# A change to a kernel

A Trainium2 kernel in raw Bass. Each change is traced through the code before it is run; then its result is given, and at the end why.

## The inputs

From the reference program:

~~~python
kernel_name = 'mk_seq_preln_d1_jaxref_r4_5c32e5'
_drawn_inputs = setup_inputs
def setup_inputs(seed: int=0):
    np.random.seed(seed)
    _w = jnp.asarray
    def _L0_attn_setup():
        import jax, jax.numpy as jnp
        import numpy as np
        B, T, D, C = (4, 2048, 256, 64)
        key = jax.random.key(seed)
        k1, k2, k3 = jax.random.split(key, 3)
        out = jax.random.normal(k1, (B, T, D), jnp.float32)
        W_write = jax.random.normal(k2, (D, D), jnp.float32) / np.float32(np.sqrt(D))
        W_read = jax.random.normal(k3, (D, D), jnp.float32) / np.float32(np.sqrt(D))
        decay = jnp.float32(4.6)
        log_alpha = jnp.log(jnp.float32(0.03))
        return {'out': out, 'W_write': W_write, 'W_read': W_read, 'decay': decay, 'log_alpha': log_alpha}
    _L0_attn_in = _L0_attn_setup()
    def _L0_ffn_setup():
        import jax, jax.numpy as jnp
        import numpy as np
        HID = 256
        INTER = 1024
        RDIM = 128
        HEADS = 4
        NUM_EXPERTS = 4096
        NUM_KEYS = 128
        TOPK = 8
        B, T = (2, 512)
        key = jax.random.key(seed)
        ks = jax.random.split(key, 8)
        s = lambda fan_in: 1.0 / np.sqrt(fan_in)
        return {'hidden_states': jax.random.normal(ks[0], (B, T, HID), jnp.float32), 'Wq': jax.random.normal(ks[1], (HEADS * RDIM, HID), jnp.float32) * s(HID), 'keys': jax.random.normal(ks[2], (HEADS, NUM_KEYS, 2, RDIM // 2), jnp.float32) * s(RDIM // 2), 'down_embed': jax.random.normal(ks[3], (NUM_EXPERTS, HID), jnp.float32) * 0.02, 'up_embed': jax.random.normal(ks[4], (NUM_EXPERTS, HID), jnp.float32) * 0.02, 'Wg': jax.random.normal(ks[5], (INTER, HID), jnp.float32) * s(HID), 'Wu': jax.random.normal(ks[6], (INTER, HID), jnp.float32) * s(HID), 'Wd': jax.random.normal(ks[7], (HID, INTER), jnp.float32) * s(INTER)}
    _L0_ffn_in = _L0_ffn_setup()
    _d = {'L0_attn_out': _L0_attn_in['out'], 'L0_attn_W_write': _L0_attn_in['W_write'], 'L0_attn_W_read': _L0_attn_in['W_read'], 'L0_attn_decay': _L0_attn_in['decay'], 'L0_attn_log_alpha': _L0_attn_in['log_alpha'], 'L0_ffn_Wq': _L0_ffn_in['Wq'], 'L0_ffn_keys': _L0_ffn_in['keys'], 'L0_ffn_down_embed': _L0_ffn_in['down_embed'], 'L0_ffn_up_embed': _L0_ffn_in['up_embed'], 'L0_ffn_Wg': _L0_ffn_in['Wg'], 'L0_ffn_Wu': _L0_ffn_in['Wu'], 'L0_ffn_Wd': _L0_ffn_in['Wd']}
    _x0 = _d['L0_attn_out']
    _d['L0_attn_out'] = jax.random.normal(jax.random.fold_in(jax.random.key(seed), 1), (8, 512, 256), dtype=_x0.dtype)
    del _x0
    return _d
def setup_inputs(seed=0):
    import zlib
    import numpy as np
    out = dict(_drawn_inputs(seed))
    spreads = {}
    factors = {'L0_ffn_Wq': 8.0, 'L0_ffn_keys': 8.0, 'L0_ffn_down_embed': 8.0, 'L0_ffn_up_embed': 8.0}
    for name, (base, spread) in spreads.items():
        noise = np.random.default_rng([zlib.crc32(name.encode()), seed]).standard_normal(out[name].shape)
        drawn = base * np.exp(spread * noise) if base else spread * noise
        out[name] = jnp.asarray(drawn.astype(out[name].dtype))
    for name, factor in factors.items():
        out[name] = (out[name] * factor).astype(out[name].dtype)
    return out
~~~

## The kernel

This version passes the check below. Parts that the changes do not touch are left out, as marked.

~~~python
from contextlib import ExitStack
import concourse.bass as bass
from concourse import mybir
ALU = mybir.AluOpType
ACT = mybir.ActivationFunctionType
F32, F16, I32, U32 = mybir.dt.float32, mybir.dt.float16, mybir.dt.int32, mybir.dt.uint32
AX_X = mybir.AxisListType.X
P = 128
NB, T, D = 8, 512, 256
NQ = T // P
KC = D // P
INTER, NIC = 1024, 1024 // P
HEADS, NK, TOPK, HALF = 4, 128, 8, 64
# ... lines 14 to 17 left out
TQ = TH // NQ
EPS = 1e-5
X_SCALE = 2.0 ** 10
W_SCALE = 2.0 ** 14
P_SCALE = 2.0 ** 12
RSQRT_SEED = 0x5F3759DF
# ... lines 24 to 32 stand in the diff
                 ident_d, diffs_d, causal_d, iota_d, rank_d, qmask_d, x2_d, tab_d, x1_d, out):
    ctx = ExitStack()
    with ctx:
        ARENA = 36520
        X1_AT = NQ * D + KC * (T + 2) + NQ * D + NQ * T - P * 6 + T + KC * D
        SECOND = X1_AT + NQ * D + 16 * P + 2 * NI * TH + 5 * 4 * D
        arena = ctx.enter_context(nc.sbuf_tensor("arena", [P, ARENA], F32))
        embs = ctx.enter_context(nc.sbuf_tensor("embs", [P, 2 * KC * NE], F32))
# ... lines 41 to 47 left out
        def sem(name):
            if name not in sems:
                sems[name] = ctx.enter_context(nc.semaphore(name))
            return sems[name]
# ... lines 52 to 61 left out
        parts = embs[:, :].bitcast(F16).rearrange("p (m s c) -> p m s c", m=NPIECE, s=2)
        def down_w(s, k, i):
            n = PIECE // P
            return parts[:, k * (NPIECE // 4) + i // n, s, (i % n) * P:(i % n + 1) * P]
        def up_w(s, i):
            n = PIECE // D
            return parts[:, NPIECE // 2 + i // n, s, (i % n) * D:(i % n + 1) * D]
        e = Region(embs)
        raw_gu = e.take(2 * KC * INTER)
        raw_wd = e.take(NIC * D)
# ... lines 72 to 79 left out
        xin = a.take(NQ * D).rearrange("p (q d) -> p q d", q=NQ)
# ... lines 81 to 83 left out
        xhat = arena[:, a.at:a.at + NQ * D].rearrange("p (q d) -> p q d", q=NQ)
# ... lines 85 to 87 left out
        x1 = a.take(NQ * D).rearrange("p (q d) -> p q d", q=NQ)
        kf_s = a.take(2 * KC * 2 * HEADS * NK, F16).rearrange("p (s k n) -> p s k n", s=2, k=KC)
        wgu_s = a.take(4 * KC * INTER, F16).rearrange("p (s g k n) -> p s g k n", s=2, g=2, k=KC)
        sim = a.take(NQ * 8 * NK).rearrange("p (q g k) -> p q g k", q=NQ, g=8)
        wd_s = a.take(2 * NIC * D, F16).rearrange("p (s c d) -> p s c d", s=2, c=NIC)
        x1k = a.take(NQ * D).rearrange("p (q d) -> p q d", q=NQ)
        x2s = a.take(2 * KC * T, F16).rearrange("p (s k t) -> p s k t", s=2, k=KC)
        h_s = a.take(2 * NIC * T, F16).rearrange("p (s c t) -> p s c t", s=2, c=NIC)
        gate = a.take(2 * T).rearrange("p (n t) -> p n t", n=2)
        h32 = a.take(2 * T).rearrange("p (n t) -> p n t", n=2)
        scaled = a.take(2 * PIECE).rearrange("p (n c) -> p n c", n=2)
        stats = a.take(NQ * 6).rearrange("p (q n) -> p q n", q=NQ)
        mv = a.take(NQ * 2).rearrange("p (q n) -> p q n", q=NQ)
        ve, nh, r0, r1, r2 = (a.take(NQ) for _ in range(5))
# ... lines 102 to 108 left out
        rank_of = [a.take(NQ * PAIRS, U32) for _ in range(2)]
        topf = a.take(2 * NQ * HEADS * TOPK).rearrange("p (g c r) -> p g c r", g=2, r=8)
        hit = [a.take(NQ * PAIRS * 8).rearrange("p (g k r) -> p g k r", k=8, r=8) for _ in range(2)]
# ... lines 112 to 152 left out
        def _(sp):
            def load_x(b):
                sp.dma_start(xin, at(x_q, b).rearrange("o t q d -> (o t) q d")).then_inc(sem("x_in"), 16)
            load_x(0)
            for dst, src in ((ident[:, :], ident_d), (ww_sb, wwrite.rearrange("(k p) d -> p k d", p=P)),
# ... lines 158 to 160 left out
                sp.dma_start(dst, src).then_inc(sem("const_in"), 16)
# ... lines 162 to 169 left out
            def store_x2(b):
                sp.wait_ge(sem("x2_lo"), 2 * b + 2)
# ... lines 172 to 175 left out
            def store_table(b):
                sp.wait_ge(sem("tab_ij"), b + 1)
                sp.wait_ge(sem("tab_lo"), b + 1)
# ... lines 179 to 183 left out
            def sequence(b, first=False, last=False):
                if not first:
                    store_table(b - 1)
                if not last:
                    prefetch(b + 1)
                store_x2(b + 1)
                store_rows(b)
# ... lines 191 to 196 left out
            sequence(0, first=True)
            with sp.Fori(1, NB - 2) as b:
                sequence(b)
            sequence(NB - 2, last=True)
            sp.wait_ge(sem("t2_full"), 2 * NB)
            sp.wait_ge(sem("x1"), 2 * NB)
            sp.wait_ge(sem("x2_out"), 16 * NB)
            sp.wait_ge(sem("tab_out"), 2 * 16 * (NB - 2))
            def load_tile(b, h):
                src = x2_d[bass.ds(b, 1)].rearrange("o p s k (q t) -> (o p) (s k q) t", q=NQ)[:, :, h * TQ:(h + 1) * TQ]
                sp.dma_start(x2_sb[:, h].rearrange("p s k (q t) -> p (s k q) t", q=NQ), src).then_inc(sem(f"x2_in{h}"), 16)
# ... lines 208 to 217 left out
                    sp.dma_start(rows(out, b, h, q), fin[(q % 2) * TQ:(q % 2 + 1) * TQ, h, q // 2]).then_inc(sem(f"stored{h}"), 16)
            for h in range(2):
                load_tab(0, h)
                load_tile(0, h)
            store_table(NB - 2)
# ... lines 223 to 230 stand in the diff
            sp.wait_ge(sem("tab_out"), 2 * 16 * NB)
            with sp.Fori(0, NB - 1) as b:
                sp.wait_ge(sem("a_built"), 8 * b + 4)
                sp.wait_ge(sem("b_built"), 8 * b + 4)
                load_tab(b + 1, 0)
# ... lines 236 to 251 left out
        def _(pe):
# ... lines 253 to 266 left out
            def transpose_rows(src, b, k, ready, full):
                pe.wait_ge(sem(ready), b + 1)
                for kc in range(KC):
                    bank_free(kc, b, k)
                    for q in range(NQ):
                        last = pe.transpose(bank[kc][:, q * P:(q + 1) * P], src[:, q, kc * P:(kc + 1) * P], ident[:, :])
                    last.then_inc(sem(full), 1)
            def t1(b):
                transpose_rows(xhat, b, 0, "xhat", "t1_full")
# ... lines 276 to 303 left out
            def similarities(b):
                pe.wait_ge(sem("x2_lo"), 2 * b + 2)
# ... lines 306 to 326 left out
            def mlp_down(b):
                for n in range(2):
                    pe.wait_ge(sem(f"sim_free{n}"), (6 - n) * b + 5 - n)
                    for q in (2 * n, 2 * n + 1):
                        last = three(bank[2 + n][:, (q % 2) * D:(q % 2 + 1) * D],
                                     lambda s, k: h_s[:, s, k, q * P:(q + 1) * P],
                                     lambda s, k: wd_s[:, s, k, :], ks=NIC,
                                     each=(lambda k: pe.wait_ge(sem("h_lo"), NIC * b + k + 1)) if q == 0 else None)
                    last.then_inc(sem("down_full"), 1)
            def table_t(b, n, bank_sem, uses):
                pe.wait_ge(sem("indices"), b + 1)
# ... lines 338 to 380 left out
            def sequence(b, first=False, last=False):
                similarities(b)
                if not last:
                    t1(b + 1)
                if first:
                    pe.wait_ge(sem("mlp_lo"), 3)
                mlp_up(b, 0)
                mlp_up(b, 1)
                if not first:
                    table_t(b - 1, 2, "sim_free0", 6 * b + NQ)
                if not last:
                    values_scores(b + 1)
                mlp_up(b, 2)
                if not last:
                    reads(b + 1)
                for c in range(3, NIC):
                    mlp_up(b, c)
                if not last:
                    t2(b + 1)
                else:
                    for n in range(2):
                        pe.wait_ge(sem(f"att_free{n}"), 6 * NB)
                    for g in range(8):
                        scatter(0, 0, g)
                mlp_down(b)
            def tile(b, h, rest, table_at=None):
                for s in range(16):
# ... lines 408 to 413 left out
                    if table_at == s:
                        table_t(NB - 1, 6, "mlp_free1", 4 * NB)
                if table_at is not None:
                    pe.wait_ge(sem("tab_ij"), NB)
                    pe.wait_ge(sem("tab_lo"), NB)
            sequence(0, first=True)
            with pe.Fori(1, NB - 1) as b:
                sequence(b)
            sequence(NB - 1, last=True)
            for s in range(8, 16):
# ... lines 424 to 437 stand in the diff
            with pe.Fori(1, NB - 1) as b:
                tile(b, 0, 2)
                tile(b, 1, 2)
            tile(NB - 1, 0, 1)
            tile(NB - 1, 1, 0)
        @block.scalar
        def _(act):
            def copy(dst, src, scale=1.0):
                return act.activation(dst, src, ACT.Copy, scale=scale)
# ... lines 447 to 453 left out
            copy(wc.rearrange("p k d -> p (k d)"), bank[0][:, :], col(ALPHA)).then_inc(sem("wc"), 1)
            act.wait_ge(sem("scal_chain"), 4)
            act.activation(decay_tab, diffs, ACT.Exp, scale=col(LOGG)).then_inc(sem("act_scal"), 1)
            def xT_out(b):
                for k in range(KC):
                    act.wait_ge(sem("t1_full"), 2 * b + k + 1)
                    copy(xT[:, k, 1:1 + T], bank[k][:, :]).then_inc(sem("xT"), 1)
                    act.wait_ge(sem("xT"), 2 * b + k + 1)
                    act.sem_inc(sem(f"att_free{k}"), 1)
            def v_out(b):
                for n in range(2):
                    act.wait_ge(sem("v_full"), 2 * b + n + 1)
                    copy(v_sb[:, 2 * n:2 * n + 2].rearrange("p q d -> p (q d)"), bank[n][:, :]).then_inc(sem("v"), 1)
# ... lines 467 to 473 left out
            def sim_out(b, q):
                for n in range(2):
# ... lines 476 to 478 left out
                    copy(sim[:, q, 4 * n:4 * n + 4].rearrange("p g k -> p (g k)"), bank[2 + n][:, :],
                         col(SIM_OUT)).then_inc(sem("sim"), 1)
                    act.wait_ge(sem("sim"), 8 * b + 2 * q + n + 1)
                    act.sem_inc(sem(f"sim_free{n}"), 1)
            def silu_gate(b, c):
                act.wait_ge(sem("gu_full"), NIC * b + c + 1)
                act.wait_ge(sem(f"mlp_free{c % 2}"), 4 * b + c // 2)
                act.activation(gate[:, c % 2], bank[4 + 2 * (c % 2)][:, :], ACT.Silu, scale=col(GATE_IN)).then_inc(sem("gate"), 1)
            def h_hi(b, c):
                act.wait_ge(sem("h32"), NIC * b + c + 1)
                act.wait_ge(sem("down_full"), 2 * b)
                copy(h_s[:, 0, c], h32[:, c % 2]).then_inc(sem("h_hi"), 1)
# ... lines 491 to 501 left out
            for k in range(4):
                copy(kf32[:, k * 512:(k + 1) * 512], bank[4 + k][:, :]).then_inc(sem("kf32"), 1)
# ... lines 504 to 508 left out
            copy(kp, kf32, col(ws + KF)).then_inc(sem("w_hi"), 1)
            copy(gp, raw_gu[:, 0:KC * INTER], col(ws + WG)).then_inc(sem("w_hi"), 1)
            copy(up_, raw_gu[:, KC * INTER:], col(ws + WU)).then_inc(sem("u_hi"), 1)
            act.wait_ge(sem("u_hi"), 1)
            copy(raw_gu[:, KC * INTER:], raw_gu[:, KC * INTER:], col(ws + WU)).then_inc(sem("u_hi"), 1)
            x2_hi(0)
            copy(dp, raw_wd, col(ws + WD_)).then_inc(sem("d_hi"), 1)
            act.wait_ge(sem("d_hi"), 1)
            copy(raw_wd, raw_wd, col(ws + WD_)).then_inc(sem("d_hi"), 1)
            def sequence(b, first=False, last=False):
                pieces = list(SPLITS.get(b, ())) if isinstance(b, int) else []
                if not first:
                    exp_scores(b - 1)
                for q in range(NQ):
                    sim_out(b, q)
                if not last:
                    xT_out(b + 1)
                silu_gate(b, 0)
                silu_gate(b, 1)
                h_hi(b, 0)
                if not first:
# ... lines 530 to 535 stand in the diff
                    if pieces:
                        emb_high(pieces.pop(0))
                    silu_gate(b, c)
                    h_hi(b, c - 1)
                h_hi(b, NIC - 1)
                if not last:
                    x2_hi(b + 1)
                for m in pieces:
# ... lines 544 to 553 stand in the diff
                act.activation(silu_z[:, s % 2], bank[2 + s % 2][:, :], ACT.Silu, scale=col(Z_IN)).then_inc(sem(f"z_free{s % 2}"), 1)
            def g_hi(b, h, s):
                act.wait_ge(sem(f"s_free{s % 2}"), 16 * b + 8 * h + s // 2 + 1)
                if not (isinstance(b, int) and b == h == s == 0):
                    act.wait_ge(sem("up"), 32 * b + 16 * h + s - 1)
                copy(g_s[:, s % 2, 0].rearrange("p i t -> p (i t)"), g32[:, s % 2]).then_inc(sem("g_hi"), 1)
            def p_out(b, h, s):
                act.wait_ge(sem("p_full"), 32 * b + 16 * h + s + 1)
                if s == 0 and not (isinstance(b, int) and b == h == 0):
# ... lines 563 to 565 left out
            def tile(b, h, rest, table_at=None):
                for s in range(16):
# ... lines 568 to 575 left out
                    if table_at == s + 1:
                        exp_scores(NB - 1)
                    if table_at == s:
                        tab_hi(NB - 1, 6)
            sequence(0, first=True)
            with act.Fori(1, MAX_SEQ[1]) as b:
                sequence(b)
            for b in range(MAX_SEQ[1], NB):
                sequence(b, last=(b == NB - 1))
            act.wait_ge(sem("gu_full"), NIC * NB)
            act.wait_ge(sem("topped"), NQ * NB)
            for s in range(16):
# ... lines 588 to 595 stand in the diff
            p_out(0, 1, 1)
            g_hi(0, 0, 0)
            tile(0, 0, 2, table_at=TABLE_AT)
            tile(0, 1, 2)
            with act.Fori(1, NB - 1) as b:
                tile(b, 0, 2)
# ... lines 602 to 605 left out
        def _(dve):
# ... lines 607 to 613 left out
            def split(dst, src, scale, hi):
                return dve.scalar_tensor_tensor(dst, src, scale, hi, ALU.mult, ALU.subtract)
            def step_past():
                dve.sem_inc(sem("dve_steps"), 1)
            def rsqrt(link):
                link(dve.tensor_scalar(ve, mv[:, :, 1], EPS, None, ALU.add))
                link(dve.tensor_scalar(nh, ve, -0.5, None, ALU.mult))
                link(dve.tensor_scalar(r0.bitcast(I32), ve.bitcast(I32), 1, None, ALU.arith_shift_right))
                link(dve.tensor_scalar(r1.bitcast(I32), r0.bitcast(I32), -1.0, float(RSQRT_SEED), ALU.mult, ALU.add))
                r = r1
                for _ in range(3):
                    link(dve.tensor_tensor(r0, r, r, ALU.mult))
                    link(dve.tensor_tensor(r0, r0, nh, ALU.mult))
                    o = r2 if r is r1 else r1
# ... lines 628 to 634 stand in the diff
                step_past()
# ... lines 636 to 642 stand in the diff
                last.then_inc(sem(done), 1)
            LN_LINKS = 2 + 4 + 9
            def ln1(b):
                link = chained("ln1_chain", LN_LINKS * b)
# ... lines 647 to 653 stand in the diff
                dve.wait_ge(sem("t1_full"), 2 * b + 2)
                for s in range(NQ):
                    dve.wait_ge(sem("s_full"), NQ * b + s + 1)
                    dve.tensor_tensor(att[s], bank[s % 2][:, 0:T - P * s], decay_tab[:, 0:T - P * s], ALU.mult).then_inc(sem("masked"), 1)
                    dve.wait_ge(sem("masked"), NQ * b + s + 1)
                    dve.sem_inc(sem(f"att_free{s % 2}"), 1)
            def add_reads(b):
                dve.wait_ge(sem("xsum"), b + 1)
                dve.wait_ge(sem("x2n"), b)
                dve.wait_ge(sem("x1_kept"), b)
                for n in range(2):
                    dve.wait_ge(sem("r_full"), 2 * b + n + 1)
                    dve.tensor_tensor(x1[:, 2 * n:2 * n + 2].rearrange("p q d -> p (q d)"), bank[n][:, :],
                                      xin[:, 2 * n:2 * n + 2].rearrange("p q d -> p (q d)"), ALU.add).then_inc(sem("x1"), 1)
# ... lines 668 to 677 stand in the diff
                    dve.wait_ge(sem("x2_hi"), 2 * b + k + 1)
# ... lines 679 to 685 stand in the diff
                    dve.wait_ge(sem("esub"), b)
                dve.wait_ge(sem("sim"), 8 * b + 2 * q + 2)
                step_past()
                for g in range(8):
                    last = dve.max(top[:, g // 4, q, g % 4], sim[:, q, g])
                last.then_inc(sem("top_chain"), 1)
# ... lines 692 to 697 stand in the diff
                last.then_inc(sem("top_chain"), 1)
                dve.wait_ge(sem("top_chain"), 5 * (NQ * b + q) + 3)
                step_past()
                for h in range(HEADS):
                    last = dve.max(best[:, q, h], comb[:, h].rearrange("p a b -> p (a b)"))
                last.then_inc(sem("top_chain"), 1)
                dve.wait_ge(sem("top_chain"), 5 * (NQ * b + q) + 4)
                step_past()
                for h in range(HEADS):
                    last = dve.max_index(besti[:, (q * HEADS + h) * 8:(q * HEADS + h) * 8 + 8], best[:, q, h],
                                         comb[:, h].rearrange("p a b -> p (a b)"))
# ... lines 709 to 714 stand in the diff
                dve.tensor_scalar(rank_of[0], besti, 3, None, ALU.logical_shift_right)
                dve.tensor_scalar(rank_of[1], besti, 7, None, ALU.bitwise_and).then_inc(sem("ranks"), 1)
                dve.wait_ge(sem("ranks"), b + 1)
                for g in range(2):
                    dve.tensor_tensor(hit[g], rank_of[g].rearrange("p (g k) -> p g k", k=8).unsqueeze(3).to_broadcast([P, NQ * HEADS, 8, 8]),
                                      rank[:, :].unsqueeze(1).unsqueeze(1).to_broadcast([P, NQ * HEADS, 8, 8]),
                                      ALU.is_equal).then_inc(sem("hit"), 1)
                dve.tensor_copy(topf, topi.rearrange("p g q h r -> p g (q h) r")).then_inc(sem("hit"), 1)
                bq = best.rearrange("p q h k -> p (q h) k")
                dve.tensor_tensor(esub.rearrange("p (g k) -> p g k", k=8), bq, bq[:, :, 0:1].to_broadcast([P, NQ * HEADS, 8]),
                                  ALU.subtract).then_inc(sem("esub"), 1)
            def indices(b):
                dve.wait_ge(sem("picks"), b + 1)
                dve.wait_ge(sem("tab_full"), b)
                dve.wait_ge(sem("indices"), b)
                dve.tensor_scalar(past, pick[0], float(NI), float(P - 1), ALU.is_ge, ALU.mult).then_inc(sem("past"), 1)
                dve.tensor_scalar(table[:, 0], pick[0], float(NI - 1), None, ALU.min)
                dve.wait_ge(sem("past"), b + 1)
                dve.tensor_tensor(table[:, 1], pick[1], past, ALU.max).then_inc(sem("indices"), 1)
            def softmax(b):
                link = chained("softmax_chain", 2 * b)
                dve.wait_ge(sem("exped"), b + 1)
                dve.wait_ge(sem("tab_full"), b)
                e3 = esub.rearrange("p (g k) -> p g k", k=8)
                link(dve.tensor_reduce(esum, e3, AX_X, ALU.add))
                link(dve.reciprocal(esum, esum))
                dve.tensor_tensor(table[:, 2, :].rearrange("p (g k) -> p g k", k=8), e3,
                                  esum.unsqueeze(2).to_broadcast([P, NQ * HEADS, 8]), ALU.mult).then_inc(sem("probs"), 1)
            def hidden(b, c):
                dve.wait_ge(sem("gate"), NIC * b + c + 1)
                dve.wait_ge(sem("h_lo"), NIC * b + max(c - 1, 0))
                dve.scalar_tensor_tensor(h32[:, c % 2], bank[5 + 2 * (c % 2)][:, :], col(H_SCALE), gate[:, c % 2],
# ... lines 747 to 756 stand in the diff
                    if q % 2:
                        dve.wait_ge(sem("x1m"), NQ * b + q + 1)
                        dve.sem_inc(sem(f"sim_free{q // 2}"), 1)
            def tab_lo(b, n):
                dve.wait_ge(sem("tab_hi"), b + 1)
                dve.wait_ge(sem("tab_ij"), b + 1)
                split(tab16[:, 3], bank[n][:, 2 * P:3 * P].rearrange("p (h t) -> p h t", h=2), P_SCALE,
                      tab16[:, 2]).then_inc(sem("tab_lo"), 1)
                dve.wait_ge(sem("tab_lo"), b + 1)
                if n == 2:
                    dve.sem_inc(sem("sim_free0"), 1)
# ... lines 768 to 773 left out
            ln1(0)
            dve.wait_ge(sem("act_scal"), 2)
            dve.wait_ge(sem("scal_chain"), 3)
            dve.scalar_tensor_tensor(col(LOGG), col(POS), -1.0, col(LNN), ALU.mult, ALU.subtract).then_inc(sem("scal_chain"), 1)
# ... lines 778 to 786 left out
            def scales(first, n, link):
                link(dve.tensor_scalar(col(mxr + first, n), col(mxr + first, n), 1e-30, None, ALU.max))
                link(dve.tensor_scalar(col(pw + first, n).bitcast(I32), col(mxr + first, n).bitcast(I32), EXPONENT, None, ALU.bitwise_and))
                link(dve.reciprocal(col(rp + first, n), col(pw + first, n)))
                link(dve.tensor_scalar(col(ws + first, n), col(rp + first, n), W_SCALE, None, ALU.mult))
# ... lines 792 to 800 left out
            masks(0)
            (kh, gh, _, _), (kl, gl, _, _) = weight_parts(0), weight_parts(1)
            dve.wait_ge(sem("w_hi"), 1)
            split(kl, kf32, col(ws + KF), kh).then_inc(sem("kf_lo"), 1)
            add_reads(0)
            ln2(0)
            x2_lo(0)
# ... lines 808 to 816 stand in the diff
                dve.tensor_reduce(col(58), raw_emb[:, bass.ds((b - MAX_SEQ[0]) * LOOK, LOOK)], AX_X, ALU.max,
                                  apply_absolute_value=True).then_inc(sem("looked"), 1)
                dve.wait_ge(sem("looked"), b)
                dve.tensor_tensor(col(mx + DN), col(mx + DN), col(58), ALU.max).then_inc(sem("mx_chain"), 1)
            def emb_scales():
                link = chained("scale2_chain")
                dve.wait_ge(sem("e_maxed"), 1)
                scales(DN, 2, link)
                link(dve.tensor_scalar(col(Z_IN), col(pw + DN), 1.0 / (X_SCALE * W_SCALE), None, ALU.mult))
                link(dve.tensor_scalar(col(PROB), col(rp + DN), 16 / P_SCALE, None, ALU.mult))
# ... lines 827 to 846 stand in the diff
                    dve.wait_ge(sem("sim_free0"), NQ)
# ... lines 848 to 889 stand in the diff
                    dve.wait_ge(sem("g_lo"), 32 * b + 16 * h + s - 1)
                if s == 0:
                    for n in range(2):
                        dve.wait_ge(sem(f"p_free{n}"), 16 * b + 8 * h + 8)
                dve.tensor_tensor(g32[:, s % 2].rearrange("p (i q t) -> p i q t", i=2, q=NQ),
# ... lines 895 to 900 left out
            def g_lo(b, h, s):
                dve.wait_ge(sem("g_hi"), 32 * b + 16 * h + s + 1)
                dve.tensor_tensor(g_s[:, s % 2, 1].rearrange("p i t -> p (i t)"), g32[:, s % 2],
                                  g_s[:, s % 2, 0].rearrange("p i t -> p (i t)"), ALU.subtract).then_inc(sem("g_lo"), 1)
            def build_a(b, h, c, step):
                tab = tab_sb[:, h]
                t0 = 16 * c
                if isinstance(b, int) and b == h == c == step == 0:
                    dve.wait_ge(sem("t2_full"), 2 * NB)
                    dve.wait_ge(sem("x1_kept"), NB)
                if step == 0:
                    dve.wait_ge(sem(f"tab_in{h}"), 16 * b + 16)
                    dve.wait_ge(sem("hit_p"), 2 * (8 * b + 4 * h + c))
                    dve.tensor_tensor(hit_i, iota[:, 0:NI].unsqueeze(1).to_broadcast([P, 16, NI]),
                                      tab[:, 0, t0:t0 + 16].unsqueeze(2).to_broadcast([P, 16, NI]), ALU.is_equal).then_inc(sem("hit_i"), 1)
                elif step == 1:
                    dve.wait_ge(sem("hit_i"), 8 * b + 4 * h + c + 1)
                    dve.wait_ge(sem("a_built"), 8 * b + 4 * h + c)
                    for m in range(2):
                        dve.tensor_tensor(hit_p[:, m], hit_i, tab[:, 2 + m, t0:t0 + 16].unsqueeze(2).to_broadcast([P, 16, NI]),
                                          ALU.mult).then_inc(sem("hit_p"), 1)
                else:
                    m = step - 2
                    dve.wait_ge(sem("hit_p"), 2 * (8 * b + 4 * h + c + 1))
                    if m == 0 and not (isinstance(b, int) and b == 0 and h == 0 and c < 2):
                        dve.wait_ge(sem("p_full"), 4 * (8 * b + 4 * h + c - 1))
                    for q in range(NQ):
                        last = dve.tensor_scalar(a_sb[:, c % 2, m, :, q, :], hit_p[:, m], qmask[:, q:q + 1], None, ALU.mult)
                    if m == 1:
                        last.then_inc(sem("a_built"), 1)
                        dve.wait_ge(sem("b_differ"), 8 * b + 4 * h + c + 1)
                        dve.tensor_scalar(b_sb[:, c % 2], b_sb[:, c % 2], 0.0, None, ALU.is_equal).then_inc(sem("b_built"), 1)
# ... lines 933 to 941 left out
            def tile(b, h, rest, table_at=None):
                for s in range(16):
                    n, m = divmod(s + 22, 16)
                    if n <= rest:
                        build_a(*after(b, h, n), m // 4, m % 4)
                    n, m = divmod(s + 1, 16)
                    if n <= rest:
                        g_lo(*after(b, h, n), m)
                    n, m = divmod(s + 2, 16)
                    if n <= rest:
# ... lines 952 to 957 stand in the diff
                    if table_at == s:
                        tab_lo(NB - 1, 6)
            def prev(b, h):
                if h == 1:
                    finish(b, 0)
                elif isinstance(b, int) and b == 0:
                    pass
                else:
                    finish(b - 1, 1)
            sequence(0, first=True)
            with dve.Fori(1, MAX_SEQ[1]) as b:
# ... lines 969 to 982 stand in the diff
            tile(0, 0, 2, table_at=TABLE_AT)
            tile(0, 1, 2)
            with dve.Fori(1, NB - 1) as b:
                tile(b, 0, 2)
                tile(b, 1, 2)
# ... lines 988 to 991 left out
        def _(pool):
            MAX = bass.bass_isa.ReduceOp.max
            pool.wait_ge(sem("xhat"), 1)
            pool.tensor_tensor(xin, xin, xhat, ALU.add).then_inc(sem("xsum"), 1)
            pool.wait_ge(sem("w_max"), 4)
            pool.partition_all_reduce(col(mxr, 4), col(mx, 4), P, MAX).then_inc(sem("w_maxed"), 1)
            _, _, uh, dh = weight_parts(0)
            _, _, ul, dl = weight_parts(1)
            pool.wait_ge(sem("u_hi"), 2)
            pool.tensor_tensor(ul, raw_gu[:, KC * INTER:], uh, ALU.subtract).then_inc(sem("mlp_lo"), 1)
            pool.wait_ge(sem("d_hi"), 2)
            pool.tensor_tensor(dl, raw_wd, dh, ALU.subtract).then_inc(sem("mlp_lo"), 1)
            def residual(b):
                pool.wait_ge(sem("xhat"), b + 1)
                pool.tensor_tensor(xin, xin, xhat, ALU.add).then_inc(sem("xsum"), 1)
            def keep(b):
                pool.wait_ge(sem("x1"), 2 * b + 2)
                pool.wait_ge(sem("x1m"), NQ * b)
                pool.sem_inc(sem("pool_steps"), 1)
                pool.tensor_copy(x1k, x1).then_inc(sem("x1_kept"), 1)
            def h_lo(b, c):
                pool.wait_ge(sem("h_hi"), NIC * b + c + 1)
                pool.tensor_tensor(h_s[:, 1, c], h32[:, c % 2], h_s[:, 0, c], ALU.subtract).then_inc(sem("h_lo"), 1)
            def select(b, g):
                if g == 0:
                    pool.wait_ge(sem("hit"), 3 * b + 3)
                    pool.wait_ge(sem("indices"), b)
# ... lines 1019 to 1022 left out
                    pool.wait_ge(sem("sel_chain"), SEL * b + n[0])
                link(pool.tensor_tensor(hit2, hit[g], topf[:, g].unsqueeze(2).to_broadcast([P, NQ * HEADS, 8, 8]), ALU.mult))
                link(pool.tensor_tensor(hit[g][:, :, :, 0:4], hit2[:, :, :, 0:4], hit2[:, :, :, 4:8], ALU.add))
                link(pool.tensor_tensor(hit2[:, :, :, 0:2], hit[g][:, :, :, 0:2], hit[g][:, :, :, 2:4], ALU.add))
                link(pool.tensor_tensor(pick[g].rearrange("p (g k) -> p g k", k=8), hit2[:, :, :, 0], hit2[:, :, :, 1], ALU.add))
                if g == 1:
# ... lines 1029 to 1041 stand in the diff
                else:
                    differ_b(0, 0, 0)
                for c in range(NIC):
# ... lines 1045 to 1054 stand in the diff
            def differ_b(b, h, c):
                if c == 0:
                    pool.wait_ge(sem(f"tab_in{h}"), 16 * b + 16)
                if isinstance(b, int) and b == 0 and h == 0 and c < 2:
                    pool.wait_ge(sem("sim_full"), 8 * NB)
                else:
                    pool.wait_ge(sem("p_full"), 4 * (8 * b + 4 * h + c - 1))
                pool.tensor_tensor(b_sb[:, c % 2], iota[:, :].unsqueeze(1).to_broadcast([P, 16, P]),
                                   tab_sb[:, h, 1, 16 * c:16 * c + 16].unsqueeze(2).to_broadcast([P, 16, P]),
                                   ALU.subtract).then_inc(sem("b_differ"), 1)
            sequence(0)
            with pool.Fori(1, MAX_SEQ[1]) as b:
                sequence(b)
# ... lines 1068 to 1071 left out
            for b in range(MAX_SEQ[1], NB):
                sequence(b, last=(b == NB - 1))
# ... lines 1074 to 1125 left out
~~~

## The check

Each version is built for the chip and then run in the instruction-level simulator with its race detector on. The run must end, and the outputs must be finite and agree with the reference within bounds. A version can fail by a data race, a semaphore race, a deadlock, NaN or inf, wrong values, a read of memory that it has not written, or a refusal by the build. The simulator fills memory that was never written with NaN and refuses most reads of bytes that still belong to an earlier tile.

## Change 1, to the kernel above

~~~diff
--- before.py
+++ after.py
@@ -24,9 +24,10 @@
 EXPONENT = 0x7F800000
 PIECE = 1024
 NPIECE = 2 * KC * NE // PIECE
-TABLE_AT = 8
+TABLE_AT = 12
+RANKS_BEFORE = 8
 MAX_SEQ = (1, 5)
-SPLITS = {5: range(0, 5), 6: range(5, 10), 7: range(10, NPIECE)}
+SPLITS = {5: range(0, NPIECE // 2), 6: range(NPIECE // 2, NPIECE)}
 LOOK = 2 * KC * NE // (MAX_SEQ[1] - MAX_SEQ[0])
 HALVES = ((0, 0), (0, 1), (1, 0))
 def dense_kernel(nc, x, wwrite, wreadT, decay, log_alpha, wq, keys, emb, wg, wu, wd,
@@ -223,8 +224,7 @@
             store_rows(NB - 1)
             sp.wait_ge(sem("x1_out"), 16 * NB)
             sp.wait_ge(sem("down_full"), 2 * NB)
-            sp.wait_ge(sem("emb_lo0"), NPIECE // 2)
-            sp.wait_ge(sem("emb_lo1"), NPIECE // 2)
+            sp.wait_ge(sem("emb_lo"), NPIECE)
             for h in range(2):
                 load_res(0, h)
             store_table(NB - 1)
@@ -424,14 +424,12 @@
                 scatter(0, 0, s)
             pe.wait_ge(sem("sim_free0"), 6 * NB)
             pe.wait_ge(sem("sim_free1"), 5 * NB)
-            for n in range(2):
-                pe.wait_ge(sem(f"emb_lo{n}"), NPIECE // 4)
+            pe.wait_ge(sem("emb_lo"), NPIECE)
             z(0, 0, 0)
             z(0, 0, 1)
             scatter(0, 1, 0)
             scatter(0, 1, 1)
             for n in range(2):
-                pe.wait_ge(sem(f"emb_lo{n}"), NPIECE // 2)
                 pe.wait_ge(sem(f"mlp_free{n}"), 4 * NB)
             tile(0, 0, 2, table_at=TABLE_AT)
             tile(0, 1, 2)
@@ -530,6 +528,9 @@
                     tab_hi(b - 1, 2)
                 if not last:
                     v_out(b + 1)
+                for _ in range(2):
+                    if pieces:
+                        emb_high(pieces.pop(0))
                 silu_gate(b, 2)
                 h_hi(b, 1)
                 for c in range(3, NIC):
@@ -544,10 +545,11 @@
                     emb_high(m)
             def emb_high(m):
                 act.wait_ge(sem("e_scales"), 1)
-                act.wait_ge(sem(f"emb_lo{m % 2}"), m // 2)
+                if m >= 2:
+                    act.wait_ge(sem("emb_lo"), m - 1)
                 copy(scaled[:, m % 2], raw_emb[:, m * PIECE:(m + 1) * PIECE], col(ws + (DN if m < NPIECE // 2 else UP))).then_inc(sem("scaled"), 1)
                 act.wait_ge(sem("scaled"), m + 1)
-                copy(parts[:, m, 0], scaled[:, m % 2]).then_inc(sem(f"emb_hi{m % 2}"), 1)
+                copy(parts[:, m, 0], scaled[:, m % 2]).then_inc(sem("emb_hi"), 1)
             def silu_of(b, h, s):
                 act.wait_ge(sem("z"), 32 * b + 16 * h + s + 1)
                 act.wait_ge(sem(f"s_free{s % 2}"), 16 * b + 8 * h + s // 2)
@@ -588,8 +590,7 @@
                 p_out(0, 0, s)
             act.wait_ge(sem("down_full"), 2 * NB)
             act.wait_ge(sem("x1m"), NQ * NB)
-            for n in range(2):
-                act.wait_ge(sem(f"emb_lo{n}"), NPIECE // 2)
+            act.wait_ge(sem("emb_lo"), NPIECE)
             silu_of(0, 0, 0)
             p_out(0, 1, 0)
             silu_of(0, 0, 1)
@@ -628,7 +629,7 @@
                     link(dve.scalar_tensor_tensor(o, r0, 1.5, r, ALU.add, ALU.mult))
                     r = o
                 return r
-            def statistics(src, link):
+            def moments(src, link):
                 for q in range(NQ):
                     last = dve.bn_stats(stats[:, q], src[:, q])
                 link(last)
@@ -636,7 +637,6 @@
                 for q in range(NQ):
                     last = dve.bn_aggr(mv[:, q], stats[:, q])
                 link(last)
-                return rsqrt(link)
             def normalise(dst, src, r, done):
                 for q in range(NQ):
                     last = dve.tensor_scalar(dst[:, q], src[:, q], mv[:, q, 0:1], r[:, q:q + 1], ALU.subtract, ALU.mult)
@@ -647,7 +647,8 @@
                 dve.wait_ge(sem("x_in"), 16 * b + 16)
                 dve.wait_ge(sem("r_full"), 2 * b)
                 dve.wait_ge(sem("x2n"), b)
-                normalise(xhat, xin, statistics(xin, link), "xhat")
+                moments(xin, link)
+                normalise(xhat, xin, rsqrt(link), "xhat")
             def masks(b):
                 dve.wait_ge(sem("r_full"), 2 * b)
                 dve.wait_ge(sem("xsum"), b + 1)
@@ -668,10 +669,12 @@
                     dve.wait_ge(sem("x1"), 2 * b + n + 1)
                     dve.sem_inc(sem(f"att_free{n}"), 1)
                 dve.sem_inc(sem("xin_used"), 1)
-            def ln2(b, hidden_between=lambda: None):
+            def ln2(b, steps_between=(lambda: None, lambda: None)):
                 link = chained("ln2_chain", LN_LINKS * b)
-                r = statistics(x1, link)
-                hidden_between()
+                moments(x1, link)
+                steps_between[0]()
+                r = rsqrt(link)
+                steps_between[1]()
                 normalise(x2n, x1, r, "x2n")
             def x2_lo(b):
                 for k in range(KC):
@@ -679,7 +682,7 @@
                     split(x2s[:, 1, k], bank[k][:, :], X_SCALE, x2s[:, 0, k]).then_inc(sem("x2_lo"), 1)
                     dve.wait_ge(sem("x2_lo"), 2 * b + k + 1)
                     dve.sem_inc(sem(f"att_free{k}"), 1)
-            def top8(b, q):
+            def top8_halves(b, q):
                 if q == 0:
                     dve.wait_ge(sem("picks"), b)
                     dve.wait_ge(sem("hit"), 3 * b)
@@ -692,6 +695,8 @@
                 dve.wait_ge(sem("top_chain"), 5 * (NQ * b + q) + 1)
                 dve.tensor_tensor(comb, top[:, 0, q, :, :].unsqueeze(3).to_broadcast([P, HEADS, 8, 8]),
                                   top[:, 1, q, :, :].unsqueeze(2).to_broadcast([P, HEADS, 8, 8]), ALU.add).then_inc(sem("top_chain"), 1)
+            def top8_pairs(b, q):
+                dve.wait_ge(sem("sim"), 8 * b + 2 * q + 2)
                 step_past()
                 for g in range(8):
                     last = dve.max_index(topi[:, g // 4, q, g % 4], top[:, g // 4, q, g % 4], sim[:, q, g])
@@ -709,6 +714,9 @@
                 last.then_inc(sem("top_chain"), 1)
                 dve.wait_ge(sem("top_chain"), 5 * (NQ * b + q) + 5)
                 dve.sem_inc(sem("topped"), 1)
+            def top8(b, q):
+                top8_halves(b, q)
+                top8_pairs(b, q)
             def ranks(b):
                 dve.wait_ge(sem("probs"), b)
                 dve.wait_ge(sem("indices"), b)
@@ -747,10 +755,10 @@
                                          ALU.mult, ALU.mult).then_inc(sem("h32"), 1)
                 dve.wait_ge(sem("h32"), NIC * b + c + 1)
                 dve.sem_inc(sem(f"mlp_free{c % 2}"), 1)
-            def add_mlp(b):
+            def add_mlp(b, half):
                 dve.wait_ge(sem("x1_out"), 16 * b)
                 dve.wait_ge(sem("x1_kept"), b + 1)
-                for q in range(NQ):
+                for q in (2 * half, 2 * half + 1):
                     dve.wait_ge(sem("down_full"), 2 * b + q // 2 + 1)
                     dve.scalar_tensor_tensor(x1m[:, q], bank[2 + q // 2][:, (q % 2) * D:(q % 2 + 1) * D], col(MLP_OUT),
                                              x1k[:, q], ALU.mult, ALU.add).then_inc(sem("x1m"), 1)
@@ -808,9 +816,6 @@
             dve.wait_ge(sem("w_hi"), 2)
             split(gl, raw_gu[:, 0:KC * INTER], col(ws + WG), gh).then_inc(sem("mlp_lo"), 1)
             dve.memset(col(mx + DN, 2), 0.0).then_inc(sem("mx_chain"), 1)
-            def emb_low(m):
-                dve.wait_ge(sem("emb_hi0"), m // 2 + 1)
-                dve.tensor_tensor(parts[:, m, 1], scaled[:, 0], parts[:, m, 0], ALU.subtract).then_inc(sem("emb_lo0"), 1)
             def look(b):
                 dve.wait_ge(sem("mx_chain"), b)
                 step_past()
@@ -827,20 +832,16 @@
                 link(dve.tensor_scalar(col(EXP_OUT), col(pw + DN), 1.0 / 16, None, ALU.mult))
                 link(dve.scalar_tensor_tensor(col(EXP_OUT), col(EXP_OUT), 1.0 / W_SCALE, col(pw + UP), ALU.mult, ALU.mult))
                 dve.sem_inc(sem("e_scales"), 1)
-            def sequence(b, first=False, last=False):
-                pieces = list(SPLITS.get(b, ())) if isinstance(b, int) else []
-                def low(m):
-                    if m % 2 == 0:
-                        emb_low(m)
+            def sequence(b, first=False):
                 if not first:
                     softmax(b - 1)
-                if not last:
-                    ln1(b + 1)
+                ln1(b + 1)
                 top8(b, 0)
-                if pieces and pieces[0] == 0:
+                if isinstance(b, int) and b == MAX_SEQ[1]:
                     emb_scales()
                 if not first:
                     indices(b - 1)
+                top8_halves(b, 1)
                 hidden(b, 0)
                 hidden(b, 1)
                 if first:
@@ -848,42 +849,47 @@
                     dve.sem_inc(sem("sim_free0"), 1)
                 else:
                     tab_lo(b - 1, 2)
-                top8(b, 1)
-                if not last:
-                    masks(b + 1)
-                else:
-                    for m in range(4):
-                        build_a(0, 0, 0, m)
+                top8_pairs(b, 1)
+                masks(b + 1)
+                top8(b, 2)
                 hidden(b, 2)
-                top8(b, 2)
-                if not last:
-                    add_reads(b + 1)
-                hidden(b, 3)
-                if last:
-                    top8(b, 3)
-                    hidden(b, 4)
-                    ranks(b)
-                else:
-                    ln2(b + 1, lambda: hidden(b, 4))
-                for c in range(5, NIC):
-                    if pieces:
-                        low(pieces.pop(0))
-                    if last and c < 7:
-                        for m in range(2):
-                            build_a(0, 0, 1, 2 * (c - 5) + m)
-                    hidden(b, c)
-                if not last:
-                    x2_lo(b + 1)
-                    top8(b, 3)
-                    ranks(b)
-                for m in pieces:
-                    low(m)
+                add_reads(b + 1)
+                ln2(b + 1, (lambda: hidden(b, 3), lambda: hidden(b, 4)))
+                hidden(b, 5)
+                top8_halves(b, 3)
+                hidden(b, 6)
+                top8_pairs(b, 3)
+                hidden(b, 7)
+                x2_lo(b + 1)
+                ranks(b)
+                add_mlp(b, 0)
                 if not isinstance(b, int):
                     look(b)
-                if last:
-                    for m in range(4):
-                        build_a(0, 0, 2, m)
-                add_mlp(b)
+                add_mlp(b, 1)
+            def last_sequence(b):
+                softmax(b - 1)
+                top8(b, 0)
+                indices(b - 1)
+                top8_halves(b, 1)
+                hidden(b, 0)
+                top8_pairs(b, 1)
+                hidden(b, 1)
+                tab_lo(b - 1, 2)
+                for q in (2, 3):
+                    top8_halves(b, q)
+                    hidden(b, 2 * q - 2)
+                    top8_pairs(b, q)
+                    hidden(b, 2 * q - 1)
+                for m in range(4):
+                    build_a(0, 0, 0, m)
+                hidden(b, 6)
+                for m in range(4):
+                    build_a(0, 0, 1, m)
+                hidden(b, 7)
+                for m in range(4):
+                    build_a(0, 0, 2, m)
+                add_mlp(b, 0)
+                add_mlp(b, 1)
             def product(b, h, s):
                 dve.wait_ge(sem(f"z_free{s % 2}"), 16 * b + 8 * h + s // 2 + 1)
                 if not (isinstance(b, int) and b == h == s == 0):
@@ -952,6 +958,8 @@
                         product(*after(b, h, n), m)
                     if s == 1:
                         prev(b, h)
+                    if table_at == s + RANKS_BEFORE:
+                        ranks(NB - 1)
                     if table_at == s + 1:
                         softmax(NB - 1)
                         indices(NB - 1)
@@ -969,14 +977,14 @@
                 sequence(b)
             dve.wait_ge(sem("mx_chain"), MAX_SEQ[1])
             dve.sem_inc(sem("e_max"), 1)
-            for b in range(MAX_SEQ[1], NB):
-                sequence(b, last=(b == NB - 1))
+            for b in range(MAX_SEQ[1], NB - 1):
+                sequence(b)
+            last_sequence(NB - 1)
             for m in range(12, 22):
                 build_a(0, m // 16, m % 16 // 4, m % 4)
             dve.wait_ge(sem("h_lo"), NIC * NB)
             dve.wait_ge(sem("down_full"), 2 * NB)
-            for n in range(2):
-                dve.wait_ge(sem(f"emb_lo{n}"), NPIECE // 2)
+            dve.wait_ge(sem("emb_lo"), NPIECE)
             product(0, 0, 0)
             product(0, 0, 1)
             g_lo(0, 0, 0)
@@ -1029,13 +1037,10 @@
                     pool.sem_inc(sem("picks"), 1)
             SEL = 8
             def emb_low(m):
-                pool.wait_ge(sem("emb_hi1"), m // 2 + 1)
-                pool.tensor_tensor(parts[:, m, 1], scaled[:, 1], parts[:, m, 0], ALU.subtract).then_inc(sem("emb_lo1"), 1)
+                pool.wait_ge(sem("emb_hi"), m + 1)
+                pool.tensor_tensor(parts[:, m, 1], scaled[:, m % 2], parts[:, m, 0], ALU.subtract).then_inc(sem("emb_lo"), 1)
             def sequence(b, last=False):
                 pieces = list(SPLITS.get(b, ())) if isinstance(b, int) else []
-                def low(m):
-                    if m % 2:
-                        emb_low(m)
                 keep(b)
                 if not last:
                     residual(b + 1)
@@ -1045,10 +1050,9 @@
                     h_lo(b, c)
                     if last and c == 2:
                         differ_b(0, 0, 1)
-                    if c >= 3 and pieces:
-                        low(pieces.pop(0))
-                for m in pieces:
-                    low(m)
+                    for _ in range(2 if c == 0 else 1):
+                        if pieces:
+                            emb_low(pieces.pop(0))
                 if not last:
                     select(b, 0)
                     select(b, 1)
~~~

### Trace

1. Diff, hunk by hunk.
- `TABLE_AT` goes from 8 to 12, `RANKS_BEFORE = 8` is new, and `SPLITS` moves to sequences 5 and 6.
- SP: one `emb_lo` wait replaces two before `load_res`.
- PE: one `emb_lo >= NPIECE` wait before `z(0,0,0)`.
- ACT: two `emb_high` calls go before `silu_gate(b, 2)`; `emb_high` uses `emb_hi` and `emb_lo`.
- DVE: `statistics` is split into `moments` and `rsqrt`; `ln2` takes two callbacks; `top8` becomes halves and pairs; `add_mlp` gets a half; `emb_low` is removed; `sequence` is reordered; `last_sequence` is new; `ranks(NB - 1)` moves into `tile`.
- Pool: `emb_low` handles every piece, two of them at `c == 0`.

2. Sizes. 4096 experts give 2·2·4096/1024 = 16 pieces, so `SPLITS` holds 0..7 for sequence 5 and 8..15 for sequence 6. All 16 are issued.

3. Can `scaled[:, m % 2]` be rewritten while Pool reads it? `emb_high(m)` waits `emb_lo >= m - 1`. Only Pool increments `emb_lo`, in order m = 0, 1, ..., so m - 1 means pieces 0..m-2 are finished. For m = 2 the value is 1, so piece 0 is done. For m = 15 it is 14, so piece 13 is done. `pool.wait_ge(sem("emb_hi"), m + 1)` comes after both the scaled copy and the high part. The operands are SBUF only, which Pool may touch. This is ordered.

4. Can ACT and Pool lock each other in sequence 5? ACT issues high 0 and 1, `silu_gate` 2, `h_hi` 1, high 2, gate 3, `h_hi` 2, and so on to high 6 at c = 7, then `h_hi` 7, `x2_hi(6)`, high 7. Pool issues `h_lo` 0, low 0, low 1, `h_lo` 1, low 2, ..., `h_lo` 6, low 7, `h_lo` 7. Low 7 waits for high 7, which follows `h_hi` 7. That needs `hidden(5, 7)`, whose wait is `h_lo >= 8*5 + 6`, met by `h_lo` 0..5. High 7 itself needs `emb_lo >= 6`, and Pool has passed seven pieces. PE's `t2(b + 1)` is issued before `mlp_down(b)`, so it does not need `h_lo` 7. No cycle shows here.

5. `top_chain` counts for one q: max makes +1, comb +2, the pair `max_index` +3, the best max +4, the last `max_index` +5. The waits +1, +3, +4, +5 keep their places. Other work between halves and pairs does not touch `top` or `comb`, and no second `top8_halves` starts before the previous pairs end (q = 1: halves, hidden 0 and 1, `tab_lo`, pairs). The single `comb` buffer is safe.

6. `ln2`: `moments` makes 2 of the links and `rsqrt` the other 4 + 9, total 15 = `LN_LINKS`. `hidden` inside does not touch `mv`. `add_mlp` halves together still cover q = 0..3, and `sim_free0` and `sim_free1` each get one increment, as PE's 6·b and 5·b counts expect.

7. `last_sequence(7)`: `build_a(0, 0, 0, ...)` waits `b_differ >= 1`, and Pool issues `differ_b(0, 0, 0)` before its c loop. `build_a(0, 0, 1, 3)` waits `b_differ >= 2`, which Pool issues after `h_lo(7, 2)`. This needs `hidden(7, 2)`, issued earlier. `build_a(0, 0, 2, ...)` needs `p_full >= 4`, hence ACT's `p_out` after its own sequence. That needs `hidden(7, 7)`, issued just before. The Pool line for the third `differ_b` is left out.

8. `ranks(7)` now runs in `tile(0, 0)` at `12 == s + 8`, s = 4. Does anything reuse `topi`, `besti`, `best` by then, and does Pool's last `select` come early enough to block a `differ_b` that DVE needs before s = 4? The allocation lines and Pool's tail are left out, so both stay open.

9. What else rests on `TABLE_AT`? In DVE's `tile(0, 0, 2, table_at=12)`, `softmax` and `indices` run at s = 11 and `tab_lo(NB - 1, 6)` at s = 12. ACT's `tab_hi` and PE's `table_t` also move to s = 12. The same loop runs ahead on the build: `n, m = divmod(s + 22, 16)`, then `build_a(*after(b, h, n), m // 4, m % 4)` if n <= 2. By hand: s = 0 gives (1, 6); s = 4 gives (1, 10); s = 9 gives (1, 15); s = 10 gives (2, 0). Two tiles after (0, 0) is (1, 0), since a sequence has tiles h = 0 and 1. So s = 10 issues `build_a(1, 0, 0, 0)`.

10. Its step 0 executes `dve.wait_ge(sem(f"tab_in{h}"), 16 * b + 16)`, that is `tab_in0 >= 32`. `load_tab(0, 0)` supplies the first 16, the value on which b = 0 waits. The second 16 comes from `load_tab(b + 1, 0)` at b = 0 in the SP `Fori(0, NB - 1)`. Before that loop SP issues `store_table(NB - 1)` and then waits `tab_out >= 2 * 16 * NB` = 256. Before the last store `tab_out` can be at most 224.

11. `store_table(7)` waits `tab_ij >= 8` and `tab_lo >= 8`. The eighth `tab_lo` increment is DVE's `tab_lo(7, 6)` at s = 12. `tab_ij` also follows the `indices(7)` of s = 11, through `table_t`, which waits `indices >= 8`. DVE issues in program order and is held at s = 10. So DVE s = 10 waits for SP's `load_tab(1, 0)`; SP waits for `tab_out` 256; that waits for the table store; and the store waits for DVE s = 11 and 12.

12. Could the old value close the same loop? With 8, `indices` ran at s = 7 and `tab_lo` at s = 8, both before s = 10, so SP could go on. Moving to 12 crosses the look-ahead: the last safe step precedes s = 10. PE also stops at s = 12 waiting for `tab_ij` and `tab_lo`, but supplies nothing that frees `tab_in0`.

13. Weighing. The embedding handoff and the split `top8` close on printed waits. Possible reuse of the ranking buffers depends on unseen layout. The cycle through `tab_in0`, `tab_out` and `tab_lo` depends on no timing and exists on every schedule. The forecast is a hang in the first scatter tile, with DVE at step 10 and SP at the last table store.

Verdict before the run: it deadlocks (chance of passing: 4 in 100).

### Result

The version deadlocked.

~~~text
DeadlockException: Deadlock detected!
simulate(): machine quiescent with 40 timeline(s) still parked — deadlock:
  core 0 I-10335: parked on SemWait { wait: SyncWait { sync_type: semaphore, id: 119, ant_name: Some("tab_in0"), wait_mode: sem_ge_reg, wait_value: None, wait_reg: Some("Pool_tmp_10191") }, receive_overhead_ns: 8 }
  core 0 I-171: parked on SemWait { wait: SyncWait { sync_type: semaphore, id: 114, ant_name: Some("tab_ij"), wait_mode: sem_ge_imm, wait_value: Some(8), wait_reg: None }, receive_overhead_ns: 0 }
  core 0 I-2046: parked on SemWait { wait: SyncWait { sync_type: semaphore, id: 161, ant_name: Some("g_lo"), wait_mode: sem_ge_imm, wait_value: Some(12), wait_reg: None }, receive_overhead_ns: 29 }
~~~

## Trying a fix

Steps 9 to 11 found it. SP is parked on `tab_ij` 8; the register-held `tab_in0` wait is Pool's, behind the same missing load. PE's `g_lo` 12 comes from DVE step 10, after its blocked `build_a`. The table must finish before step 10, so `TABLE_AT` returns to 8.

~~~diff
--- before.py
+++ after.py
@@ -25,5 +25,5 @@
 PIECE = 1024
 NPIECE = 2 * KC * NE // PIECE
-TABLE_AT = 12
+TABLE_AT = 8
 RANKS_BEFORE = 8
 MAX_SEQ = (1, 5)
~~~

DVE now issues `indices(7)` at step 7 and `tab_lo(7, 6)` at step 8, before `build_a(1, 0, 0, 0)` at step 10, so SP can store the table and load `tab_in0` 32. PE and ACT move by the same constant. `ranks(7)` still fires, at step 0. The risk is that its buffers or Pool's left-out `select` order clash there, or that a race was hidden behind the hang; the failed run passed step 4, which makes this unlikely. Chance of passing: 85 in 100.

The patched version passed the check.

The patched version passed, which confirms that the cycle closes through `TABLE_AT`; it was not run on a chip. The patch cures the fault and gives up the later placement of `softmax`, `indices` and the table work. `RANKS_BEFORE` stays, so `ranks(7)` is still inside `tile`, at step 0. That `g_lo` 12 is PE's, and that Pool's wait needs the same load, rests on left-out lines. The bodies of `after` and `load_tab`, and the increment of `tab_ij`, are also left out: that step 10 builds tile (1, 0), and that its load makes `tab_in0` 32, is inferred from their use. A value of 9 was not tried.

## Why change 1 failed

In a look-ahead loop on an in-order engine, work that frees a load must be issued before the first look-ahead step that waits for that load. Here the second load of `tab_in0` stands behind the last table store, and `build_a` reaches it at s = 10. Before the change, `TABLE_AT = 8` kept both `indices` and `tab_lo` ahead of that step.

By the code the waits can never be met, so a chip would hang too (not run).

The trace in hindsight. The forecast was right. Steps 9 to 11 decided it, and their 32, 256, 224, s = 10, 11 and 12 recount correctly.

Step 12 is false in "PE also stops at s = 12 waiting for `tab_ij` and `tab_lo`": those waits follow the 16-step loop; only `table_t` is at s = 12. It is also false in "supplies nothing that frees `tab_in0`": `table_t` fills the bank that `tab_lo(7, 6)` reads, hence feeds the store.

Step 7 guesses "hence ACT's `p_out`": the scatter body is left out. Step 8's doubt about `select` blocking `differ_b` likely closes, since Pool reached a register-valued `tab_in0` wait. Buffer reuse with `ranks` at s = 4 stays unsettled; the patched version runs it at s = 0.

To carry over. When a step is moved later inside a software-pipelined loop, find the iteration at which the look-ahead on the same in-order engine first waits for a load that has not yet been issued, and check that whatever this engine supplies, directly or through other engines, to the waits of the load's issuer is issued before it.
